# A change to a kernel

A Trainium2 kernel in Tile for eight cores. Each change is traced through the code before it is run; then its result is given, and at the end why.

## The inputs

From the reference program:

~~~python
kernel_name = 'mk_adaln_d2_jaxref_r8_30acf8'
~~~

The reference program's inputs, by name, type and shape, before any split over the cores:

~~~text
L0_attn_x: bfloat16 [4, 512, 256]
L0_attn_Wq: bfloat16 [256, 256]
L0_attn_Wk: bfloat16 [256, 256]
L0_attn_Wv: bfloat16 [256, 256]
L0_attn_Wo: bfloat16 [256, 256]
L0_attn_bo: bfloat16 [256]
L0_ffn_w_gate: bfloat16 [1024, 256]
L0_ffn_w_up: bfloat16 [1024, 256]
L0_ffn_w_down: bfloat16 [256, 1024]
L0_c: bfloat16 [4, 256]
L0_wmod: bfloat16 [256, 1536]
L1_attn_Wq: bfloat16 [1024, 256]
L1_attn_Wkv: bfloat16 [2048, 256]
L1_attn_q_scale: bfloat16 [128]
L1_attn_k_scale: bfloat16 [128]
L1_attn_Wg: bfloat16 [8, 256]
L1_attn_bg: bfloat16 [8]
L1_attn_Wo: bfloat16 [256, 1024]
L1_ffn_router_w: bfloat16 [8, 256]
L1_ffn_gate_up_proj: bfloat16 [8, 256, 1024]
L1_ffn_down_proj: bfloat16 [8, 512, 256]
L1_ffn_shared_gate_w: bfloat16 [256, 512]
L1_ffn_shared_up_w: bfloat16 [256, 512]
L1_ffn_shared_down_w: bfloat16 [512, 256]
L1_c: bfloat16 [4, 256]
L1_wmod: bfloat16 [256, 1536]
~~~

## The kernel

This version passes the check below. Parts that the changes do not touch are left out, as marked.

~~~python
from contextlib import ExitStack
import numpy as np
import ml_dtypes
from concourse import bass, mybir
from concourse.libnrt import (
    PhysicalAddress,
    get_dma_mask_from_physical,
    logical_to_physical_core_id,
)
from concourse.kernels.custom_comms.operand import DstId, remote_transfer
from concourse.kernels.custom_comms.mesh import tile_mesh_allgather_device
BF = mybir.dt.bfloat16
F32 = mybir.dt.float32
F32R = mybir.dt.float32r
HF = mybir.dt.float16
AF = mybir.ActivationFunctionType
ALU = mybir.AluOpType
AX = mybir.AxisListType
ET = mybir.EngineType
NEG = -1e30
I32 = mybir.dt.int32
GROUPS = [list(range(8))]
def input_shard_spec():
    ab = ("core_a", "core_b")
    return {
        "L0_attn_x": (ab, None, None),
        "L0_c": (ab, None),
        "L1_c": (ab, None),
        "L0_attn_Wq": (None, "hbm"),
        "L0_attn_Wk": (None, "hbm"),
        "L0_attn_Wv": (None, "hbm"),
    }
def _split3(v):
    bf = ml_dtypes.bfloat16
    v = v.astype(np.float32)
    a = v.astype(bf)
    r = v - a.astype(np.float32)
    b = r.astype(bf)
    c = (r - b.astype(np.float32)).astype(bf)
    return a, b, c
# ... lines 41 to 65 left out
def kernel(tc, ins, outs):
# ... lines 67 to 80 left out
    ):
        pools = {}
        def bank(nm, shape=(128, 512), dt=F32, tag="b"):
            return pools[tag].tile(list(shape), dt, name=nm, tag=tag)
        mid = bank
        stack = ExitStack()
        def phase(nm, **bufs):
            stack.close()
            for tag, n in bufs.items():
                pools[tag] = stack.enter_context(tc.psum_pool(name="p" + tag + nm, bufs=n))
        phase("a", b=2, t=1, o=1, f=2)
        x4 = S.tile([128, 4, 256], BF, name="x4", tag="tg2a")
# ... lines 93 to 97 left out
        c2 = S.tile([128, 2, 2], BF, name="c2")
        nc.scalar.dma_start(out=c2[:, 0, :], in_=ins["L0_c"][0, :].rearrange("(p t) -> p t", t=2))
        nc.scalar.dma_start(out=c2[:, 1, :], in_=ins["L1_c"][0, :].rearrange("(p t) -> p t", t=2))
        idall = S.tile([128, 130], F32, name="id32")
        id32 = idall[:, 0:128]
        wm0a = S.tile([128, 2, 512], BF, name="wm0a")
        wm0b = S.tile([128, 2, 1024], BF, name="wm0b", tag="tgva")
        wm1 = S.tile([128, 2, 1536], BF, name="wm1", tag="tg12a")
        def wm(L, t, m):
            if L:
                return wm1[:, t, 256 * m : 256 * m + 256]
            if m < 2:
                return wm0a[:, t, 256 * m : 256 * m + 256]
            return wm0b[:, t, 256 * m - 512 : 256 * m - 256]
        wm0 = ins["L0_wmod"][:, :].rearrange("(p t) f -> p t f", t=2)
        nc.sync.dma_start(out=wm0a[:], in_=wm0[:, :, 0:512])
        wqkv = S.tile([128, 3, 2, 128], BF, name="wqkv")
# ... lines 115 to 117 left out
        cb = S.tile([32, 1152], BF, name="cb", tag="tg3b")
        nc.sync.dma_start(out=cb[:], in_=cb_d[bass.ds(par, 1), :, :].rearrange("o p f -> p (o f)"))
        ca = S.tile([128, 896], BF, name="ca")
        nc.sync.dma_start(out=ca[:], in_=ca_d[bass.ds(par, 1), :, :].rearrange("o p f -> p (o f)"))
        nc.sync.dma_start(out=wm0b[:], in_=wm0[:, :, 512:1536])
        wo0 = S.tile([128, 2, 256], BF, name="wo0")
        nc.sync.dma_start(out=wo0[:], in_=ins["L0_attn_Wo"][:, :].rearrange("(s p) f -> p s f", s=2))
        bo = S.tile([128, 256], BF, name="bo")
        nc.sync.dma_start(out=bo[:], in_=ins["L0_attn_bo"][:].unsqueeze(0).to_broadcast([128, 256]))
        xw = S.tile([128, 3, 256], BF, name="xw")
# ... lines 128 to 132 left out
        gu_n = S.tile([128, 2, 4, 2, 256], BF, name="gu_n", tag="tg8a")
        for i, nm in enumerate(("L0_ffn_w_gate", "L0_ffn_w_up")):
            nc.sync.dma_start(out=gu_n[:, i], in_=ins[nm][:, :].rearrange("(k p t) d -> p k t d", p=128, t=2))
        wd_n = S.tile([128, 2, 1024], BF, name="wd_n", tag="tg4a")
        nc.sync.dma_start(out=wd_n[:], in_=ins["L0_ffn_w_down"][:, :].rearrange("(t p) h -> p t h", p=128))
        qkv_n = S.tile([128, 24, 256], BF, name="qkv_n", tag="tg12b")
        nc.sync.dma_start(out=qkv_n[:, 0:8], in_=ins["L1_attn_Wq"][:, :].rearrange("(h p) d -> p h d", p=128))
        nc.sync.dma_start(out=qkv_n[:, 8:24], in_=ins["L1_attn_Wkv"][:, :].rearrange("(h p) d -> p h d", p=128))
        wo_n = S.tile([128, 2, 1024], BF, name="wo_n", tag="tg4b")
        nc.sync.dma_start(out=wo_n[:], in_=ins["L1_attn_Wo"][:, :].rearrange("(t p) m -> p t m", p=128))
        rg_n = S.tile([16, 256], BF, name="rg_n")
        nc.sync.dma_start(out=rg_n[0:8, :], in_=ins["L1_attn_Wg"][:, :])
        nc.sync.dma_start(out=rg_n[8:16, :], in_=ins["L1_ffn_router_w"][:, :])
        bg = S.tile([128, 8], BF, name="bg")
        nc.sync.dma_start(out=bg[:], in_=ins["L1_attn_bg"][:].unsqueeze(0).to_broadcast([128, 8]))
        qks = S.tile([128, 2], BF, name="qks")
        nc.sync.dma_start(out=qks[:, 0:1], in_=ins["L1_attn_q_scale"][:].unsqueeze(1))
        nc.sync.dma_start(out=qks[:, 1:2], in_=ins["L1_attn_k_scale"][:].unsqueeze(1))
        nc.sync.dma_start(out=wm1[:], in_=ins["L1_wmod"][:, :].rearrange("(p t) f -> p t f", t=2))
        egl, edl = [None, None], [None, None]
        def load_expert(e):
            nc.sync.dma_start(
                out=egl[e // 6][:, e % 6], in_=ins["L1_ffn_gate_up_proj"][e].rearrange("(p t) f -> p t f", t=2)
            )
            nc.sync.dma_start(
                out=edl[e // 4][:, e % 4], in_=ins["L1_ffn_down_proj"][e].rearrange("(j p) f -> p j f", p=128)
            )
        egl[0] = S.tile([128, 6, 2, 1024], BF, name="egu0")
        edl[0] = S.tile([128, 4, 4, 256], BF, name="edn0")
# ... lines 162 to 167 left out
        mhalf = S.tile([128, 8], F32, name="mhalf")
        nc.vector.memset(mhalf[:], -0.5)
        mone = S.tile([128, 4], F32, name="mone")
        nc.gpsimd.memset(mone[:], -1.0)
        ones_b = S.tile([128, 128], BF, name="ones_b")
        nc.vector.memset(ones_b[:], 1.0)
        ones_r = S.tile([128, 2], F32R, name="ones_r")
        nc.vector.memset(ones_r[:].bitcast(F32), 1.0)
        modc, gat, rgat, scol = [None, None], [None, None], [None, None], [None, None]
        def silu_col(L):
            th = S.tile([128, 2], F32, name=f"th{L}")
            nc.scalar.activation(th[:], c2[:, L, :], AF.Tanh, scale=0.5)
            sc = S.tile([128, 2], F32, name=f"sc{L}")
            nc.vector.scalar_tensor_tensor(sc[:], th[:], 1.0, c2[:, L, :], ALU.add, ALU.mult)
            scb = S.tile([128, 2], HF, name=f"scb{L}")
            nc.vector.tensor_scalar(scb[:], sc[:], 0.5, None, ALU.mult)
            scol[L] = scb
        def modulation(L, m0, m1):
            mc = modc[L]
            n = m1 - m0
            pc = bank(f"pc{L}", (128, 12), tag="o" if m1 == 2 else "f")
            for i in range(n):
                for two in range(2):
# ... lines 191 to 198 left out
            def evac():
                nc.vector.tensor_copy(mc[:, m0:m1].rearrange("p a b -> p (a b)"), pc[:, 0 : 2 * n])
                for m in range(m0, m1):
                    if m in (1, 4):
                        eng = nc.vector if m1 == 2 else nc.gpsimd
                        eng.tensor_scalar(mc[:, m, :], mc[:, m, :], 1.0, None, ALU.add)
                if m1 == 6 and L == 0:
                    gate_cols(L)
            return evac
        gmt = [None, None]
        def gate_cols(L):
            g = modc[L][:].rearrange("p (a b) c -> p a b c", b=3)[:, :, 2, :]
            gm = S.tile([128, 2, 2, 2], F32, name=f"gm{L}")
            gmt[L] = gm
            hi = S.tile([128, 2, 2], F32, name=f"ghi{L}")
            lo = S.tile([128, 2, 2], F32, name=f"glo{L}")
            sg = S.tile([128, 2, 2], F32, name=f"gsgn{L}")
            P = nc.gpsimd
            P.tensor_scalar(hi[:], g, 0.25, None, ALU.max)
            P.tensor_scalar(lo[:], g, -0.25, None, ALU.min)
            P.tensor_scalar(sg[:], g, 0.0, 0.5, ALU.is_ge, ALU.mult)
            P.tensor_scalar(sg[:], sg[:], -0.25, None, ALU.add)
            P.tensor_tensor(hi[:], hi[:], lo[:], ALU.add)
            P.tensor_tensor(gm[:, 0], hi[:], sg[:], ALU.add)
            P.tensor_tensor(
                gm[:, 1].rearrange("p a b -> p (a b)"), gm[:, 0].rearrange("p a b -> p (a b)"), mone[:], ALU.pow
            )
            gd = nc.dram_tensor(f"gate_rows{L}", [4, 256], F32)
            nc.gpsimd.dma_start(
                out=gd[:, :].rearrange("k (p u) -> p k u", u=2), in_=gm[:].rearrange("p i a u -> p (i a) u")
            )
            gt = S.tile([128, 2, 2, 256], F32, name=f"gt{L}")
            nc.gpsimd.dma_start(
                out=gt[:].rearrange("p i a c -> p (i a c)"),
                in_=gd[:, :].rearrange("k c -> (k c)").unsqueeze(0).to_broadcast([128, 1024]),
            )
            gat[L], rgat[L] = gt[:, 0], gt[:, 1]
        for L in range(2):
            modc[L] = S.tile([128, 6, 2], F32, name=f"mc{L}")
        def rsqrt(out, x, nm, shape):
            t1 = S.tile(shape, F32, name=nm + "t1")
            t2 = S.tile(shape, F32, name=nm + "t2")
            V = nc.vector
            steps = [
                lambda: V.tensor_scalar(out.bitcast(I32), x.bitcast(I32), -0.5, float(0x5F3759DF), ALU.mult, ALU.add)
            ]
            for _ in range(2):
                steps.append(lambda: V.scalar_tensor_tensor(t1[:], out, -0.5, out, ALU.mult, ALU.mult))
                steps.append(lambda: V.tensor_tensor(t2[:], t1[:], x, ALU.mult))
                steps.append(lambda: V.scalar_tensor_tensor(out, t2[:], 1.5, out, ALU.add, ALU.mult))
            return steps
        def layernorm_T(nm, tiles, emit, cols, pair=False, wide=False, after_stats=None, before_emit=None):
            n = len(tiles)
            st = S.tile([128, n, 6], F32, name=nm + "st")
            mv = S.tile([128, n, 2], F32, name=nm + "mv")
            if any(P < 128 for _, P in tiles):
                nc.gpsimd.memset(mv[:], 1.0)
            for i, (ap, P) in enumerate(tiles):
                nc.vector.bn_stats(st[0:P, i, :], ap)
                nc.vector.bn_aggr(mv[0:P, i, :], st[0:P, i, :])
            if after_stats:
                after_stats()
            ve = S.tile([128, n], F32, name=nm + "ve")
            nc.vector.tensor_scalar(ve[:], mv[:, :, 1], 1e-5, None, ALU.add)
            rs = S.tile([128, n], F32, name=nm + "rs")
            nc.gpsimd.tensor_tensor(rs[:], ve[:], mhalf[:, 0:n], ALU.pow)
            nmr = S.tile([128, n], F32, name=nm + "nmr")
            nc.vector.scalar_tensor_tensor(nmr[:], mv[:, :, 0], -1.0, rs[:], ALU.mult, ALU.mult)
            total = sum(P for _, P in tiles)
            if pair:
                pts = [mid(nm + "pt", (128, 512))]
            else:
                pts = [bank(nm + "pt", tag="f" if wide else "b") for _ in range(2)]
            for i, (ap, P) in enumerate(tiles):
                xn = R.tile([128, 256], BF if pair else F32, name=nm + "xn", tag="xn", bufs=3)
                if i % 2:
                    nc.scalar.activation(
                        xn[0:P, :], ap, AF.Identity, bias=nmr[0:P, i : i + 1], scale=rs[0:P, i : i + 1]
                    )
                else:
                    nc.vector.tensor_scalar(
                        xn[0:P, :], ap, mv[0:P, i, 0:1], rs[0:P, i : i + 1], ALU.subtract, ALU.mult
                    )
                dst = slice(cols[i], cols[i] + P)
                if pair:
                    nc.tensor.transpose(pts[0][:, dst], xn[0:P, :].bitcast(F32), id32[0:P, 0:P])
                else:
                    xv = xn[0:P, :].rearrange("p (q u) -> p q u", u=2)
                    for two in range(2):
                        nc.tensor.transpose(pts[two][:, dst], xv[:, :, two], id32[0:P, 0:P])
            if before_emit:
                before_emit()
            if pair:
                pv = pts[0][:, 0:total].bitcast(BF).rearrange("p (t u) -> p t u", u=2)
                emit(0, pv[:, :, 0])
                emit(1, pv[:, :, 1])
            else:
                emit(0, pts[0][:, 0:total])
                emit(1, pts[1][:, 0:total])
        def mod_dve(out, src, mc, s_i, c_i, two):
            nc.vector.tensor_scalar(
                out, src, mc[:, c_i, two : two + 1], mc[:, s_i, two : two + 1], ALU.mult, ALU.add
            )
        def mod_act(out, src, mc, s_i, c_i, two):
            nc.scalar.activation(
                out, src, AF.Identity, bias=mc[:, s_i, two : two + 1], scale=mc[:, c_i, two : two + 1]
            )
        def mod_into(hT, mc, s_i, c_i):
            def emit(two, src):
                n = src.shape[-1]
                (mod_dve, mod_act)[two](hT[:, two, 0:n], src, mc, s_i, c_i, two)
            return emit
        hT = S.tile([128, 2, 2, 512], BF, name="hT", tag="tg_woT")
        h32 = [None, None]
        def emit_a0(two, src):
            h32[two] = R.tile([128, 512], F32, name="h32", tag="r2k", bufs=6)
            if two == 0:
                mod_dve(h32[0][:], src, modc[0], 0, 1, two)
                return
            mod_act(h32[1][:], src, modc[0], 0, 1, two)
            nc.scalar.copy(hT[:, 0, 0, :], h32[0][:])
            nc.vector.tensor_copy(hT[:, 0, 1, :], h32[1][:])
            nc.vector.tensor_tensor(hT[:, 1, 0, :], h32[0][:], hT[:, 0, 0, :], ALU.subtract)
            nc.gpsimd.tensor_tensor(hT[:, 1, 1, :], h32[1][:], hT[:, 0, 1, :], ALU.subtract)
            silu_col(1)
        wz = S.tile([128, 512], BF, name="wz", tag="tgx1")
        nc.vector.memset(wz[:], 0.0)
        def warm_pe(n, tag="b"):
            pwm = bank("pwm", tag=tag)
            for k in range(n):
                nc.tensor.matmul(pwm[:], ones_b[:], wz[:], start=True, stop=True, skip_group_check=True)
        wpad = S.tile([128, 2, 2, 8, 64], BF, name="wpad", tag="tg2c")
        nc.vector.memset(wpad[:], 0.0)
        man = ExitStack()
        man.enter_context(tc.manual_schedule(engines={ET.PE, ET.Activation, ET.DVE}))
        warm_pe(16)
        def a0_after():
            silu_col(0)
            for qk in range(2):
                for two in range(2):
                    src = wqkv[:, qk, two, :].rearrange("p (l d) -> p l d", d=16)
                    nc.scalar.activation(
                        wpad[:, qk, two, :, 0:48].rearrange("p l (r d) -> p l r d", d=16),
                        src.unsqueeze(2).to_broadcast([128, 8, 3, 16]), AF.Copy, scale=1.0 if qk else 0.25,
                    )
        def a0_before():
            modulation(0, 0, 2)()
        layernorm_T(
            "a0", [(x4[:, t, :], 128) for t in range(4)], emit_a0, [0, 128, 256, 384], wide=True,
            after_stats=a0_after, before_emit=a0_before,
        )
        QK = S.tile([128, 4, 2, 512], BF, name="QK", tag="tgQK")
        warm_pe(5)
        def proj_pair(p):
            pq = [None, None]
            for qk in (1, 0):
                pq[qk] = bank("pq", tag="f")
                for n4, (hl, two) in enumerate(((0, 1), (0, 0), (1, 0), (1, 1))):
                    nc.tensor.matmul(
# ... lines 358 to 362 left out
                    )
                sel = 640 + 128 * p if qk else 512
                nc.tensor.matmul(pq[qk][:], cb[0:32, sel : sel + 128], cb[0:32, 0:512], start=False, stop=True)
            for qk in (1, 0):
                hi = R.tile([128, 512], BF, name="hi", tag="hi", bufs=2)
                nc.scalar.copy(hi[:], pq[qk][:])
                nc.vector.scalar_tensor_tensor(
                    QK[:, p, qk, :], hi[:], idall[:, 128 + qk : 129 + qk], pq[qk][:], ALU.mult, ALU.add
                )
        vhl = S.tile([128, 4, 8, 33], BF, name="vhl", tag="tgsgu")
        nc.gpsimd.memset(vhl[:, :, :, 32:33], 1.0)
        def proj_v():
            pv_ = bank("pv", (128, 4, 128), tag="f")
            for t in range(4):
                for two in range(2):
                    for hl in range(2):
                        nc.tensor.matmul(
                            pv_[:, t, :], hT[:, hl, two, 128 * t : 128 * t + 128], wqkv[:, 2, two, :],
                            start=(two == 0 and hl == 0), stop=(two == 1 and hl == 1),
                        )
            pvv = pv_[:].rearrange("p t (l d) -> p t l d", d=16)
            nc.scalar.copy(vhl[:, :, :, 0:16], pvv)
            nc.vector.tensor_tensor(vhl[:, :, :, 16:32], pvv, vhl[:, :, :, 0:16], ALU.subtract)
        fill = []
        pools["ftag"] = "f"
        def pair_T(nm, blocks, n):
            out = S.tile([128, n, 2, 128], BF, name=nm, tag="tg_" + nm)
            def group(b0):
                m = min(4, n - b0)
                pt = bank("ptw", (128, 4, 2, 128), BF, tag=pools["ftag"])
                for b in range(m):
                    src = blocks[b0 + b].rearrange("p (q u) -> p q u", u=2)
                    for two in range(2):
                        nc.tensor.transpose(pt[:, b, two, :], src[:, :, two], idb)
                copy = nc.scalar.copy if pools["ftag"] == "f" else nc.vector.tensor_copy
                return lambda: copy(out[:, b0 : b0 + m], pt[:, 0:m])
            for b0 in range(0, n, 4):
                fill.append(lambda b0=b0: group(b0))
            return out
        guT = pair_T("guT", [gu_n[:, i, k, t, :] for i in range(2) for k in range(4) for t in range(2)], 16)
        wdT = pair_T("wdT", [wd_n[:, t, 256 * k : 256 * k + 256] for k in range(4) for t in range(2)], 8)
        early, fill = fill, []
        qkvT = pair_T("qkvT", [qkv_n[:, h, :] for h in range(24)], 24)
        woT = S.tile([128, 8, 256], BF, name="woT", tag="tg_woT")
        def wo_fill(t):
            pt = bank("ptwo", (128, 8, 128), BF, tag=pools["ftag"])
            for h in range(8):
                nc.tensor.transpose(pt[:, h, :], wo_n[:, t, 128 * h : 128 * h + 128], idb)
            return lambda: nc.scalar.copy(woT[:, :, 128 * t : 128 * t + 128], pt[:])
        fill.append(lambda: wo_fill(0))
        fill.append(lambda: wo_fill(1))
        rgT = S.tile([128, 16, 2], BF, name="rgT")
        def rg_fill():
            prg = bank("prg", (128, 16), tag=pools["ftag"])
            nc.tensor.transpose(prg[:, 0:16], rg_n[:, :].bitcast(F32), id32[0:16, 0:16])
            return lambda: nc.vector.tensor_copy(rgT[:].rearrange("p a b -> p (a b)").bitcast(F32), prg[:, 0:16])
        late, g = fill, early
        fill = [lambda: modulation(0, 2, 6)] + g + [lambda: modulation(1, 0, 6), rg_fill]
        ctxp = S.tile([128, 576, 2], BF, name="ctxp")
        nc.gpsimd.memset(ctxp[:, 0:64, :], 0.0)
        units = [(qt, [a, a + 1]) for qt in (3, 2) for a in (0, 2, 4, 6)]
        units += [(qt, [a, a + 2, a + 1, a + 3]) for qt in (1, 0) for a in (0, 4)]
        st_ps, st_p, st_pt, st_po, st_nm = {}, {}, {}, {}, {}
        def stage_scores(u):
            qt, hl = units[u]
            nh, n, q0 = len(hl), 128 * (qt + 1), 128 * qt
            ps = bank("ps", (128, 1024))[:].rearrange("p (h n) -> p h n", h=nh)
            half = nh // 2
            for b in range(2):
# ... lines 432 to 443 left out
            nm = R.tile([128, 4], F32, name="nm", tag="nm", bufs=3)
            nc.vector.tensor_reduce(nm[:, 0:nh], ps[:, :, 0:n], AX.X, ALU.max, negate=True)
            st_nm[u] = nm
            st_p[u] = R.tile([128, 1024], HF, name="P", tag="r2k", bufs=6)
            return ps
        def stage_exp(u, ps):
            qt, hl = units[u]
            n = 128 * (qt + 1)
            for i in range(len(hl)):
                nc.scalar.activation(
                    st_p[u][:, n * i : n * i + n], ps[:, i, 0:n], AF.Exp, bias=st_nm[u][:, i : i + 1]
                )
        def stage_transpose(u):
            qt, hl = units[u]
            nb = (qt + 1) * len(hl)
            pt = pools["t"].tile([128, 8, 128], HF, name="pt", tag="t")
            pT = R.tile([128, 8, 128], HF, name="pTa", tag="r2k", bufs=6)
            for b in range(nb):
                nc.tensor.transpose(pt[:, b, :], st_p[u][:, 128 * b : 128 * b + 128], idh)
            nc.vector.tensor_copy(pT[:, 0:nb], pt[:, 0:nb])
            st_pt[u] = pT
        def stage_pv(u):
# ... lines 466 to 468 left out
            if first:
                st_po[qt] = pools["o"].tile([128, 8, 33], F32, name="po", tag="o")
            po = st_po[qt]
            for i, l in enumerate(hl):
                for kt in range(nk):
                    nc.tensor.matmul(
                        po[:, l, :], st_pt[u][:, i * nk + kt, :], vhl[:, kt, l, :],
                        start=(first and i == 0 and kt == 0), stop=(kt == nk - 1), skip_group_check=True,
                    )
            if 7 not in hl:
                return []
            cx = R.tile([128, 8, 16], F32, name="cx", tag="cx")
            def divide():
                ri = R.tile([128, 8], F32, name="ri", tag="ri")
                nc.vector.reciprocal(ri[:], po[:, :, 32])
                ct = R.tile([128, 8, 32], F32, name="ct", tag="ct")
                nc.vector.tensor_tensor(
                    ct[:], po[:, :, 0:32], ri[:].unsqueeze(2).to_broadcast([128, 8, 32]), ALU.mult
                )
                nc.vector.tensor_tensor(cx[:], ct[:, :, 0:16], ct[:, :, 16:32], ALU.add)
            c0 = 64 + 128 * qt
            pcx = []
            def turn():
                pcx.append(bank("pcx", (128, 128), tag="f"))
                nc.tensor.transpose(pcx[0][:], cx[:].rearrange("p a b -> p (a b)"), id32)
            def store():
                nc.scalar.copy(ctxp[:, c0 : c0 + 128, 0], pcx[0][:])
                nc.vector.tensor_tensor(
                    ctxp[:, c0 : c0 + 128, 1], pcx[0][:], ctxp[:, c0 : c0 + 128, 0], ALU.subtract
                )
            divide()
            return [turn, store]
        TT = [(0, 128, 64), (1, 128, 192), (2, 64, 0)]
        x1 = S.tile([128, 3, 256], F32, name="x1", tag="tgx1")
        tmpx = S.tile([128, 256], F32, name="tmpx", tag="tgbog")
        xb = S.tile([128, 3, 256], F32, name="xb", tag="tg3")
        def add_base(psum_ap, base_ap, P):
            nc.tensor.matmul(psum_ap, id32[0:P, 0:P], base_ap, start=True, stop=False, skip_group_check=True)
# ... lines 507 to 511 left out
        for k in range(nu + 2):
# ... lines 513 to 516 left out
            if k == 6:
                for i, P, _ in TT:
                    nc.gpsimd.tensor_tensor(tmpx[0:P, :], xw[0:P, i, :], rgat[0][0:P, 0, :], ALU.mult)
                    nc.gpsimd.tensor_tensor(xb[0:P, i, :], tmpx[0:P, :], bo[0:P, :], ALU.add)
            if k < nu:
                stage_exp(k, st_ps[k])
# ... lines 523 to 529 left out
            if k >= 2:
                for f in [q.pop(0) for q in fin if q]:
                    f()
                fin.append(stage_pv(k - 2))
            if fill and k >= 2:
                evac = fill.pop(0)()
        while any(fin):
            for f in [q.pop(0) for q in fin if q]:
                f()
        pyx = bank("py", (128, 1024))
        for i, P, _ in TT:
            nc.tensor.matmul(
                pyx[0:P, 256 * i : 256 * i + 256], id32[0:P, 0:P], xb[0:P, i, :],
                start=(i != 1), stop=False, skip_group_check=True,
            )
        fill += late[:6]
        while fill:
            if evac:
                evac()
            evac = fill.pop(0)()
        evac()
        warm_pe(4)
        ctxr = S.tile([128, 2, 320, 2], BF, name="ctxr")
        with tc.collective(replica_groups=GROUPS, shared_outs=[ctxr[:]], sems=1, stream="pair") as cc:
            for arm in tc.SwitchCoreId([ET.Pool]):
                me = arm.logical % 8
                base = arm.logical - me
                sp = me % 2
                transfers, taken = [], 0
                for r in (me, me ^ 1):
                    ph = logical_to_physical_core_id(base + r, arm.node_id_4, trn_type="TRN2")
# ... lines 561 to 577 left out
        gate_cols(1)
        for i, P, c0 in TT:
            py = pyx[:, 256 * i : 256 * i + 256]
            for s in range(2):
                for hl in range(2):
                    nc.tensor.matmul(
                        py[0:P, :], ctxr[:, s, c0 : c0 + P, hl], wo0[:, s, :],
                        start=False, stop=(s == 1 and hl == 1), skip_group_check=True,
                    )
        for i, P, c0 in TT:
            nc.vector.tensor_tensor(
                x1[0:P, i, :], pyx[0:P, 256 * i : 256 * i + 256], gat[0][0:P, 0, :], ALU.mult
            )
        for f in late[6:]:
            f()()
        man.close()
        phase("b", b=8)
        pools["ftag"] = "b"
        sgu = S.tile([128, 2, 2, 512], BF, name="sgu", tag="tgsgu")
        nc.sync.dma_start(out=sgu[:, 0], in_=ins["L1_ffn_shared_gate_w"][:, :].rearrange("(p t) f -> p t f", t=2))
        nc.sync.dma_start(out=sgu[:, 1], in_=ins["L1_ffn_shared_up_w"][:, :].rearrange("(p t) f -> p t f", t=2))
        sdn = S.tile([128, 4, 256], BF, name="sdn", tag="tg2a")
        nc.sync.dma_start(out=sdn[:], in_=ins["L1_ffn_shared_down_w"][:, :].rearrange("(j p) f -> p j f", p=128))
        egl[1] = S.tile([128, 2, 2, 1024], BF, name="egu1", tag="tgQK")
        edl[1] = S.tile([128, 4, 4, 256], BF, name="edn1", tag="tg8a")
        for e in range(4, 8):
            load_expert(e)
        COLS = [0, 128, 256]
        h2T = S.tile([128, 2, 320], BF, name="h2T")
        layernorm_T("f0", [(x1[0:P, i, :], P) for i, P, _ in TT], mod_into(h2T, modc[0], 3, 4), COLS, pair=True)
        junk = S.tile([128, 4], F32, name="junk")
        nc.scalar.activation(junk[0:64, 0:1], x1[0:64, 2, 0:1], AF.Silu)
        gT = S.tile([128, 8, 320], BF, name="gT", tag="tg5a")
        for j in range(8):
# ... lines 612 to 618 left out
            si = R.tile([128, 320], BF, name="si", tag="si", bufs=2)
# ... lines 620 to 622 left out
        x2 = S.tile([128, 3, 256], F32, name="x2", tag="tg3b")
        x1g = S.tile([128, 3, 256], F32, name="x1g", tag="tg3")
        for i, P, _ in TT:
            nc.gpsimd.tensor_tensor(x1g[0:P, i, :], x1[0:P, i, :], rgat[0][0:P, 1, :], ALU.mult)
        pyl = []
        for i, P, _ in TT:
            pyl.append(bank("py2", (128, 256)))
            add_base(pyl[i][0:P, :], x1g[0:P, i, :], P)
        for i, P, _ in TT:
            py = pyl[i]
            for j in range(8):
                for t in range(2):
                    nc.tensor.matmul(
                        py[0:P, 128 * t : 128 * t + 128],
                        gT[:, j, COLS[i] : COLS[i] + P],
                        wdT[:, 2 * (j // 2) + t, j % 2, :],
                        start=False, stop=(j == 7), skip_group_check=True,
                    )
            nc.vector.tensor_tensor(x2[0:P, i, :], py[0:P, :], gat[0][0:P, 1, :], ALU.mult)
        h3T = S.tile([128, 2, 384], HF, name="h3T", tag="tg2c")
        nc.gpsimd.memset(h3T[:, :, 320:384], 0.0)
        layernorm_T("a1", [(x2[0:P, i, :], P) for i, P, _ in TT], mod_into(h3T, modc[1], 0, 1), [64, 192, 0])
        man.enter_context(tc.manual_schedule(engines={ET.PE, ET.Activation, ET.DVE}))
        x2g = S.tile([128, 2, 256], F32, name="x2g", tag="tgx1")
        for i in range(2):
            nc.gpsimd.tensor_tensor(x2g[:, i, :], x2[:, i, :], rgat[1][:, 0, :], ALU.mult)
        qT = S.tile([128, 8, 256], HF, name="qT", tag="tg4a")
        kT = S.tile([128, 8, 384], HF, name="kT", tag="tg12a")
        sqk = S.tile([128, 1], F32, name="sqk")
        nc.gpsimd.tensor_tensor(sqk[:], qks[:, 0:1], qks[:, 1:2], ALU.mult)
        ksq = S.tile([128, 3, 8, 128], F32, name="ksq", tag="tg12b")
        nk01 = S.tile([128, 2, 8], F32, name="nk01")
        rk01 = S.tile([128, 2, 8], F32, name="rk01")
        nk2 = S.tile([128, 8], F32, name="nk2")
        rk2 = S.tile([128, 8], F32, name="rk2")
        nq = S.tile([128, 2, 8], F32, name="nq")
        rq8 = S.tile([128, 2, 8], F32, name="rq8")
        va = S.tile([128, 3, 8, 128], HF, name="va", tag="tgva")
        def project(nm, w0, kt):
            pk = [bank(nm) for _ in range(2)]
            for hb in range(2):
                for two in range(2):
                    nc.tensor.matmul(
                        pk[hb][:],
                        h3T[:, two, 128 * kt : 128 * kt + 128],
                        qkvT[:, w0 + 4 * hb : w0 + 4 + 4 * hb, two, :],
                        start=(two == 0), stop=(two == 1),
                    )
            return [x[:].rearrange("p (h d) -> p h d", d=128) for x in pk]
        pkl = {}
        def k_square(kt):
            P = 64 if kt == 2 else 128
            pkl[kt] = project("pk", 8, kt)
            for hb in range(2):
                sl = ksq[0:P, kt, 4 * hb : 4 * hb + 4]
                nc.scalar.activation(sl, pkl[kt][hb][0:P], AF.Square)
        def k_sums(kt):
            P = 64 if kt == 2 else 128
            for hb in range(2):
                sl = ksq[0:P, kt, 4 * hb : 4 * hb + 4]
                if kt < 2:
                    nc.vector.tensor_reduce(nk01[:, kt, 4 * hb : 4 * hb + 4], sl, AX.X, ALU.add)
                else:
                    nc.vector.tensor_reduce(nk2[0:P, 4 * hb : 4 * hb + 4], sl, AX.X, ALU.add)
        def k_normal(kt):
            P = 64 if kt == 2 else 128
            kn = R.tile([128, 8, 128], HF, name="kn", tag="r2k", bufs=6)
            pt = []
            def half(hb):
                r = rk01[:, kt, 4 * hb : 4 * hb + 4] if kt < 2 else rk2[0:P, 4 * hb : 4 * hb + 4]
                nc.vector.tensor_tensor(
                    kn[0:P, 4 * hb : 4 * hb + 4], pkl[kt][hb][0:P],
                    r.unsqueeze(2).to_broadcast([P, 4, 128]), ALU.mult,
                )
                if not pt:
                    pt.append(bank("ptk", (128, 8, 128), HF))
                for h in range(4 * hb, 4 * hb + 4):
                    nc.tensor.transpose(pt[0][:, h, 0:P], kn[0:P, h, :], idh[0:P, 0:P])
                if hb == 1:
                    nc.scalar.copy(kT[:, :, 128 * kt : 128 * kt + P], pt[0][:, :, 0:P])
            return [lambda: half(0), lambda: half(1)]
        def v_tile(kt):
            pv = project("pvb", 16, kt)
            for hb in range(2):
                nc.scalar.copy(va[:, kt, 4 * hb : 4 * hb + 4], pv[hb])
        pssl = []
        def q_pair(h0):
            pq = bank("pq1", (128, 2, 256))
            for hq in range(2):
                for two in range(2):
                    nc.tensor.matmul(
                        pq[:, hq, :], qkvT[:, h0 + hq, two, :], h3T[:, two, 64:320],
                        start=(two == 0), stop=(two == 1),
                    )
            sq = R.tile([128, 2, 256], F32R, name="sq", tag="r2k", bufs=6)
            nc.scalar.activation(sq[:], pq[:], AF.Square)
            dst = qT[:, h0 : h0 + 2, :]
            if h0 >= 4:
                nc.scalar.activation(dst, pq[:], AF.Copy, scale=sqk[:, 0:1])
                return sq, None
            return sq, lambda: nc.vector.tensor_scalar(dst, pq[:], sqk[:, 0:1], None, ALU.mult)
        def q_sums(h0, sq):
            if not pssl:
                pssl.append(bank("pss", (128, 2, 8, 2)))
            for h2 in range(2):
                for i in range(2):
                    nc.tensor.matmul(
                        pssl[0][:, i, h0 + h2, :], sq[:, h2, 128 * i : 128 * i + 128], ones_r[:],
                        start=True, stop=True, skip_group_check=True,
                    )
        def interleave(a, b):
            a, b = list(a), list(b)
            while a or b:
                for z in (a, b):
                    if z:
                        z.pop(0)()
        V = nc.vector
        k_square(0)
        k_sums(0)
        k_square(1)
        k_sums(1)
        sqs, qe = [], []
        for h0 in (0, 2):
            sq, ev = q_pair(h0)
            sqs.append(sq)
            qe.append(ev)
        V.tensor_scalar(nk01[:], nk01[:], 1e-24, None, ALU.max)
        st = rsqrt(rk01[:], nk01[:], "rk01", [128, 2, 8])
        interleave(st[:3], qe)
        q_sums(0, sqs[0])
        for h0 in (4, 6):
            sqs.append(q_pair(h0)[0])
        for f in st[3:]:
            f()
        for i in (1, 2, 3):
            q_sums(2 * i, sqs[i])
        k_square(2)
        st = [lambda: V.tensor_scalar(nq[:], pssl[0][:, :, :, 0], 1.0 / 64, 1e-24 / 64, ALU.mult, ALU.max)]
        st += rsqrt(rq8[:], nq[:], "rq8", [128, 2, 8])
        kn0 = k_normal(0) + k_normal(1)
        kn0[0]()
        kn0[1]()
        interleave(st, kn0[2:])
        v_tile(0)
        k_sums(2)
        nc.gpsimd.tensor_scalar(nk2[0:64], nk2[0:64], 1e-24, None, ALU.max)
        nc.gpsimd.tensor_tensor(rk2[0:64], nk2[0:64], mhalf[0:64], ALU.pow)
        gsig = S.tile([128, 2, 8], F32, name="gsig")
        def out_gates():
            pgt = mid("pgt", (128, 2, 8))
            for i in range(2):
                for two in range(2):
                    nc.tensor.matmul(
                        pgt[:, i, :], h3T[:, two, 64 + 128 * i : 192 + 128 * i], rgT[:, 0:8, two],
                        start=(two == 0), stop=(two == 1), skip_group_check=True,
                    )
            gz = S.tile([128, 2, 8], F32, name="gz")
            nc.vector.tensor_tensor(gz[:], pgt[:], bg[:].unsqueeze(1).to_broadcast([128, 2, 8]), ALU.add)
            nc.scalar.activation(gsig[:], gz[:], AF.Tanh, scale=0.5)
            nc.vector.tensor_scalar(gsig[:], gsig[:], 1.0, 0.5, ALU.add, ALU.mult)
        x3 = S.tile([128, 2, 256], F32, name="x3", tag="tg3")
        asum = S.tile([128, 2, 8], F32, name="asum")
        pa, oT, st_pt1 = [None, None], [None, None], {}
        for i in range(2):
            pa[i] = R.tile([128, 8, 256], HF, name="pa", tag="pT", bufs=2)
            nc.gpsimd.memset(pa[i][:, :, 192:256], 0.0)
        def a_scores(u):
            i, hp = divmod(u, 4)
            k0, h0 = 128 * i, 2 * hp
            ps = bank("ps1", (128, 2, 192))
            nc.tensor.matmul(
                ps[:], idb, mask1[i][:, 0:192].unsqueeze(1).to_broadcast([128, 2, 192]),
                start=True, stop=False, skip_group_check=True,
            )
            for hq in range(2):
                nc.tensor.matmul(
                    ps[:, hq, :], qT[:, h0 + hq, k0 : k0 + 128], kT[:, h0 + hq, k0 : k0 + 192],
                    start=False, stop=True, skip_group_check=True,
                )
            nm = R.tile([128, 2], F32, name="nm1", tag="nm1", bufs=3)
            nc.vector.tensor_reduce(nm[:], ps[:], AX.X, ALU.max, negate=True)
            nb = R.tile([128, 2], F32, name="nb1", tag="nb1", bufs=3)
            nc.vector.tensor_tensor(nb[:], nm[:], rq8[:, i, h0 : h0 + 2], ALU.mult)
            return ps, nb
        def a_exp(u, ps, nb):
            i, hp = divmod(u, 4)
            h0 = 2 * hp
            for hq in range(2):
                nc.scalar.activation(
                    pa[i][:, h0 + hq, 0:192], ps[:, hq, :], AF.Exp,
                    bias=nb[:, hq : hq + 1], scale=rq8[:, i, h0 + hq : h0 + hq + 1],
                    accum_out=asum[:, i, h0 + hq : h0 + hq + 1],
                )
        def a_norm(u):
            i, hp = divmod(u, 4)
            h0 = 2 * hp
            rr = R.tile([128, 2], F32, name="rr1", tag="rr1", bufs=3)
            nc.vector.reciprocal(rr[:], asum[:, i, h0 : h0 + 2])
            nc.vector.tensor_tensor(rr[:], rr[:], gsig[:, i, h0 : h0 + 2], ALU.mult)
            for hq in range(2):
                dst = pa[i][:, h0 + hq, 0:192]
                eng = nc.vector if hq or u > 5 else nc.gpsimd
                eng.tensor_scalar(dst, dst, rr[:, hq : hq + 1], None, ALU.mult)
        def a_transpose(u):
            i, hp = divmod(u, 4)
            pt = bank("pt1", (128, 2, 2, 128), HF)
            for hq in range(2):
                for ch in range(2):
                    nc.tensor.transpose(
                        pt[:, hq, ch, :], pa[i][:, 2 * hp + hq, 128 * ch : 128 * ch + 128], idh
                    )
            pT = R.tile([128, 2, 2, 128], HF, name="pT1", tag="r2k", bufs=6)
            nc.vector.tensor_copy(pT[:], pt[:])
            st_pt1[u] = pT
        pyl = []
        def a_out(u):
            i, hp = divmod(u, 4)
            for h in (2 * hp, 2 * hp + 1):
                nc.tensor.matmul(
                    pyl[i][:], oT[i][:, h, :], woT[:, h, :], start=False, stop=(h == 7), skip_group_check=True
                )
            if hp == 3:
                nc.vector.tensor_tensor(x3[:, i, :], pyl[i][:], gat[1][:, 0, :], ALU.mult)
        def a_pv(u):
            if u > 0:
# ... lines 848 to 852 left out
            if hp == 0:
                oT[i] = R.tile([128, 8, 128], HF, name="oT", tag="r2k", bufs=6)
                pyl.append(bank("py3", (128, 256)))
                add_base(pyl[i][:], x2g[:, i, :], 128)
            po = bank("po1", (128, 2, 128))
            for hq in range(2):
                for ch in range(2):
                    nc.tensor.matmul(
                        po[:, hq, :], va[:, i + ch, 2 * hp + hq, :], pT[:, hq, ch, :],
                        start=(hq == 0 and ch == 0), stop=(ch == 1), skip_group_check=True,
                    )
            nc.scalar.copy(oT[i][:, 2 * hp : 2 * hp + 2, :], po[:])
        st_a = {0: a_scores(0)}
        out_gates()
        for u in range(12):
            if u + 1 < 8:
                st_a[u + 1] = a_scores(u + 1)
            if u < 8:
                a_exp(u, *st_a[u])
            if u == 0:
                v_tile(1)
            if u == 1:
                for f in k_normal(2):
                    f()
                v_tile(2)
            if 0 <= u - 1 < 8:
                a_norm(u - 1)
            if 0 <= u - 2 < 8:
                a_transpose(u - 2)
            if 0 <= u - 3 < 8:
                a_pv(u - 3)
        a_pv(8)
        man.close()
        seln = S.tile([128, 8, 128], BF, name="seln")
        nc.gpsimd.memset(seln[:], 0.0)
        for h in range(8):
            nc.gpsimd.tensor_copy(seln[:, h, :], idb[:, h : h + 1].to_broadcast([128, 128]))
        h4T = S.tile([128, 2, 256], HF, name="h4T")
        h4F = S.tile([128, 2, 256], F32, name="h4F", tag="tg2d")
        def emit_f1(two, src):
            if two == 0:
                mod_dve(h4F[:, 0, :], src, modc[1], 3, 4, 0)
                return
            mod_act(h4F[:, 1, :], src, modc[1], 3, 4, 1)
            nc.vector.tensor_copy(h4T[:, 0, :], h4F[:, 0, :])
            nc.scalar.copy(h4T[:, 1, :], h4F[:, 1, :])
        layernorm_T("f1", [(x3[:, i, :], 128) for i in range(2)], emit_f1, [0, 128])
        nc.scalar.activation(junk[:, 2:3], x3[:, 1, 0:1], AF.Silu)
        rt32 = S.tile([128, 2, 8], F32, name="rt32")
        nc.gpsimd.tensor_copy(rt32[:], rgT[:, 8:16, :].rearrange("p e u -> p u e"))
        plg = mid("plg", (128, 2, 8))
        for i in range(2):
            for two in range(2):
                nc.tensor.matmul(
                    plg[:, i, :], h4F[:, two, 128 * i : 128 * i + 128], rt32[:, two, :],
                    start=(two == 0), stop=(two == 1), skip_group_check=True,
                )
        hs = S.tile([128, 4, 256], BF, name="hs", tag="tgx1")
        for j in range(4):
# ... lines 912 to 918 left out
            si = R.tile([128, 256], BF, name="sis", tag="si", bufs=2)
            nc.scalar.activation(si[:], pgs[:, 0, :], AF.Silu)
            nc.vector.tensor_tensor(hs[:, j, :], pgs[:, 1, :], si[:], ALU.mult)
        lg = S.tile([128, 2, 8], F32, name="lg")
        nc.vector.tensor_copy(lg[:], plg[:])
        mx = S.tile([128, 2], F32, name="mx")
        nc.vector.tensor_reduce(mx[:], lg[:], AX.X, ALU.max)
        sgm = S.tile([128, 2], F32, name="sgm")
        nc.scalar.activation(sgm[:], mx[:], AF.Tanh, scale=0.5)
        nc.vector.tensor_scalar(sgm[:], sgm[:], 1.0, 0.5, ALU.add, ALU.mult)
        oh = S.tile([128, 2, 2, 8], F32, name="oh")
        eq = S.tile([128, 2, 8], F32, name="eq")
        cum = S.tile([128, 2, 8], F32, name="cum")
# ... lines 932 to 942 left out
        ohT = S.tile([128, 2, 256], HF, name="ohT")
        nc.gpsimd.memset(ohT[:], 0.0)
        nc.vector.tensor_copy(ohT[0:8].rearrange("p a b -> p (a b)"), poh[0:8, :])
        psc = mid("psc", (128, 256))
        nc.tensor.matmul(psc[:], ones_b[:], ohT[:, 1, :], start=True, stop=True)
        xs = S.tile([128, 2, 256], HF, name="xs", tag="tgmpad")
        for two in range(2):
            nc.vector.tensor_tensor(xs[:, two, :], psc[:], h4T[:, two, :], ALU.mult)
        msk = S.tile([128, 8, 256], BF, name="msk", tag="tg4b")
        xe = S.tile([128, 8, 2, 256], HF, name="xe", tag="tg_guT")
# ... lines 953 to 959 left out
        hr = S.tile([128, 4, 256], BF, name="hr", tag="tg3b")
        he3 = S.tile([128, 3, 8, 256], BF, name="he3", tag="tg12b")
        he1 = S.tile([128, 8, 256], BF, name="he1", tag="tg5a")
        he = [he3[:, 0], he3[:, 1], he3[:, 2], he1[:]]
        for j in range(4):
            pge = mid("pge", (128, 2, 256))
            for i in range(2):
                for e in range(8):
                    for two in range(2):
                        f0 = 512 * i + 128 * j
                        nc.tensor.matmul(
                            pge[:, i, :], egl[e // 6][:, e % 6, two, f0 : f0 + 128], xe[:, e, two, :],
                            start=(e == 0 and two == 0), stop=(e == 7 and two == 1), skip_group_check=True,
                        )
            si = R.tile([128, 256], BF, name="sie", tag="si", bufs=2)
            nc.scalar.activation(si[:], pge[:, 0, :], AF.Silu)
            nc.vector.tensor_tensor(hr[:, j, :], pge[:, 1, :], si[:], ALU.mult)
            for e in range(8):
                eng = nc.vector if e % 2 else nc.gpsimd
                eng.tensor_tensor(he[j][:, e, :], hr[:, j, :], msk[:, e, :], ALU.mult)
        ob = S.tile([128, 2, 256], BF, name="ob", tag="tgbog")
        x3g = S.tile([128, 2, 256], F32, name="x3g", tag="tgx3g")
# ... lines 982 to 995 left out
        allo = S.tile([128, 8, 512], BF, name="allo", tag="tg_qkvT")
# ... lines 997 to 1004 left out
~~~

## The check

Each version is built for the chip and then run in the instruction-level simulator with its race detector on. The run must end, and the outputs must be finite and agree with the reference within bounds. A version can fail by a data race, a semaphore race, a deadlock, NaN or inf, wrong values, a read of memory that it has not written, or a refusal by the build. The simulator fills memory that was never written with NaN and refuses most reads of bytes that still belong to an earlier tile. Tile gives a tile its slot at its first write; tiles of one tag take their slots in the order in which the code first writes them, while other ready work may be reordered; a deadlock over slots is found when the kernel is built.

## Change 1, to the kernel above

~~~diff
--- before.py
+++ after.py
@@ -224,11 +224,12 @@
                 gm[:, 1].rearrange("p a b -> p (a b)"), gm[:, 0].rearrange("p a b -> p (a b)"), mone[:], ALU.pow
             )
             gd = nc.dram_tensor(f"gate_rows{L}", [4, 256], F32)
-            nc.gpsimd.dma_start(
+            q = nc.sync if L else nc.gpsimd
+            q.dma_start(
                 out=gd[:, :].rearrange("k (p u) -> p k u", u=2), in_=gm[:].rearrange("p i a u -> p (i a) u")
             )
             gt = S.tile([128, 2, 2, 256], F32, name=f"gt{L}")
-            nc.gpsimd.dma_start(
+            q.dma_start(
                 out=gt[:].rearrange("p i a c -> p (i a c)"),
                 in_=gd[:, :].rearrange("k c -> (k c)").unsqueeze(0).to_broadcast([128, 1024]),
             )
@@ -321,7 +322,7 @@
             nc.vector.tensor_tensor(hT[:, 1, 0, :], h32[0][:], hT[:, 0, 0, :], ALU.subtract)
             nc.gpsimd.tensor_tensor(hT[:, 1, 1, :], h32[1][:], hT[:, 0, 1, :], ALU.subtract)
             silu_col(1)
-        wz = S.tile([128, 512], BF, name="wz", tag="tgx1")
+        wz = S.tile([128, 512], BF, name="wz")
         nc.vector.memset(wz[:], 0.0)
         def warm_pe(n, tag="b"):
             pwm = bank("pwm", tag=tag)
@@ -389,12 +390,12 @@
             out = S.tile([128, n, 2, 128], BF, name=nm, tag="tg_" + nm)
             def group(b0):
                 m = min(4, n - b0)
-                pt = bank("ptw", (128, 4, 2, 128), BF, tag=pools["ftag"])
+                pt = bank("ptw", (128, 4, 2, 128), BF, tag="f")
                 for b in range(m):
                     src = blocks[b0 + b].rearrange("p (q u) -> p q u", u=2)
                     for two in range(2):
                         nc.tensor.transpose(pt[:, b, two, :], src[:, :, two], idb)
-                copy = nc.scalar.copy if pools["ftag"] == "f" else nc.vector.tensor_copy
+                copy = nc.vector.tensor_copy if b0 % 8 and pools["ftag"] == "v" else nc.scalar.copy
                 return lambda: copy(out[:, b0 : b0 + m], pt[:, 0:m])
             for b0 in range(0, n, 4):
                 fill.append(lambda b0=b0: group(b0))
@@ -405,7 +406,7 @@
         qkvT = pair_T("qkvT", [qkv_n[:, h, :] for h in range(24)], 24)
         woT = S.tile([128, 8, 256], BF, name="woT", tag="tg_woT")
         def wo_fill(t):
-            pt = bank("ptwo", (128, 8, 128), BF, tag=pools["ftag"])
+            pt = bank("ptwo", (128, 8, 128), BF, tag="f")
             for h in range(8):
                 nc.tensor.transpose(pt[:, h, :], wo_n[:, t, 128 * h : 128 * h + 128], idb)
             return lambda: nc.scalar.copy(woT[:, :, 128 * t : 128 * t + 128], pt[:])
@@ -413,7 +414,7 @@
         fill.append(lambda: wo_fill(1))
         rgT = S.tile([128, 16, 2], BF, name="rgT")
         def rg_fill():
-            prg = bank("prg", (128, 16), tag=pools["ftag"])
+            prg = bank("prg", (128, 16), tag="f")
             nc.tensor.transpose(prg[:, 0:16], rg_n[:, :].bitcast(F32), id32[0:16, 0:16])
             return lambda: nc.vector.tensor_copy(rgT[:].rearrange("p a b -> p (a b)").bitcast(F32), prg[:, 0:16])
         late, g = fill, early
@@ -542,13 +543,15 @@
                 pyx[0:P, 256 * i : 256 * i + 256], id32[0:P, 0:P], xb[0:P, i, :],
                 start=(i != 1), stop=False, skip_group_check=True,
             )
-        fill += late[:6]
+        pools["ftag"] = "v"
+        fill += late[:5]
         while fill:
             if evac:
                 evac()
             evac = fill.pop(0)()
         evac()
-        warm_pe(4)
+        pools["ftag"] = "f"
+        warm_pe(2)
         ctxr = S.tile([128, 2, 320, 2], BF, name="ctxr")
         with tc.collective(replica_groups=GROUPS, shared_outs=[ctxr[:]], sems=1, stream="pair") as cc:
             for arm in tc.SwitchCoreId([ET.Pool]):
@@ -588,11 +591,10 @@
             nc.vector.tensor_tensor(
                 x1[0:P, i, :], pyx[0:P, 256 * i : 256 * i + 256], gat[0][0:P, 0, :], ALU.mult
             )
-        for f in late[6:]:
+        for f in late[5:]:
             f()()
         man.close()
         phase("b", b=8)
-        pools["ftag"] = "b"
         sgu = S.tile([128, 2, 2, 512], BF, name="sgu", tag="tgsgu")
         nc.sync.dma_start(out=sgu[:, 0], in_=ins["L1_ffn_shared_gate_w"][:, :].rearrange("(p t) f -> p t f", t=2))
         nc.sync.dma_start(out=sgu[:, 1], in_=ins["L1_ffn_shared_up_w"][:, :].rearrange("(p t) f -> p t f", t=2))
@@ -641,7 +643,7 @@
             nc.vector.tensor_tensor(x2[0:P, i, :], py[0:P, :], gat[0][0:P, 1, :], ALU.mult)
         h3T = S.tile([128, 2, 384], HF, name="h3T", tag="tg2c")
         nc.gpsimd.memset(h3T[:, :, 320:384], 0.0)
-        layernorm_T("a1", [(x2[0:P, i, :], P) for i, P, _ in TT], mod_into(h3T, modc[1], 0, 1), [64, 192, 0])
+        layernorm_T("a1", [(x2[0:P, i, :], P) for i, P, _ in TT], mod_into(h3T, modc[1], 0, 1), [64, 192, 0], after_stats=lambda: warm_pe(12))
         man.enter_context(tc.manual_schedule(engines={ET.PE, ET.Activation, ET.DVE}))
         x2g = S.tile([128, 2, 256], F32, name="x2g", tag="tgx1")
         for i in range(2):
@@ -756,17 +758,12 @@
             f()
         for i in (1, 2, 3):
             q_sums(2 * i, sqs[i])
-        k_square(2)
         st = [lambda: V.tensor_scalar(nq[:], pssl[0][:, :, :, 0], 1.0 / 64, 1e-24 / 64, ALU.mult, ALU.max)]
         st += rsqrt(rq8[:], nq[:], "rq8", [128, 2, 8])
         kn0 = k_normal(0) + k_normal(1)
         kn0[0]()
         kn0[1]()
         interleave(st, kn0[2:])
-        v_tile(0)
-        k_sums(2)
-        nc.gpsimd.tensor_scalar(nk2[0:64], nk2[0:64], 1e-24, None, ALU.max)
-        nc.gpsimd.tensor_tensor(rk2[0:64], nk2[0:64], mhalf[0:64], ALU.pow)
         gsig = S.tile([128, 2, 8], F32, name="gsig")
         def out_gates():
             pgt = mid("pgt", (128, 2, 8))
@@ -869,9 +866,14 @@
                 st_a[u + 1] = a_scores(u + 1)
             if u < 8:
                 a_exp(u, *st_a[u])
-            if u == 0:
-                v_tile(1)
+            if u < 2:
+                v_tile(u)
             if u == 1:
+                k_square(2)
+                k_sums(2)
+                nc.gpsimd.tensor_scalar(nk2[0:64], nk2[0:64], 1e-24, None, ALU.max)
+                nc.gpsimd.tensor_tensor(rk2[0:64], nk2[0:64], mhalf[0:64], ALU.pow)
+            if u == 2:
                 for f in k_normal(2):
                     f()
                 v_tile(2)
@@ -896,7 +898,7 @@
             mod_act(h4F[:, 1, :], src, modc[1], 3, 4, 1)
             nc.vector.tensor_copy(h4T[:, 0, :], h4F[:, 0, :])
             nc.scalar.copy(h4T[:, 1, :], h4F[:, 1, :])
-        layernorm_T("f1", [(x3[:, i, :], 128) for i in range(2)], emit_f1, [0, 128])
+        layernorm_T("f1", [(x3[:, i, :], 128) for i in range(2)], emit_f1, [0, 128], after_stats=lambda: warm_pe(12))
         nc.scalar.activation(junk[:, 2:3], x3[:, 1, 0:1], AF.Silu)
         rt32 = S.tile([128, 2, 8], F32, name="rt32")
         nc.gpsimd.tensor_copy(rt32[:], rgT[:, 8:16, :].rearrange("p e u -> p u e"))
~~~

### Trace

1. The hunks, in order.
   - `gate_cols`: both DMAs through `gate_rows{L}` move to `nc.sync` when L is 1.
   - `wz`: leaves tag `tgx1` for its own tag (512 × 2 = 1024 B per partition).
   - `pair_T`, `wo_fill`, `rg_fill`: PSUM tag fixed at "f". The copy engine is DVE when `b0 % 8` is nonzero and `ftag` is "v", else ScalarE.
   - Tail of attention 0: `ftag` is "v" for `late[:5]`, then "f"; `warm_pe(2)` replaces `warm_pe(4)`; `late[5:]` runs after x1; the "b" setting goes.
   - `layernorm_T` a1 and f1: `warm_pe(12)` as `after_stats`.
   - Attention 1: `k_square(2)`, `k_sums(2)` and the rk2 pair move to u == 1, `v_tile(0)` to u == 0, `k_normal(2)` and `v_tile(2)` to u == 2.

2. `gate_cols(1)`. Does SP have a legal transfer, and is the read of `gd` behind its write? The write has 128 × 4 runs of two fp32, no cast and no accumulate. The source broadcast has the form that `bo` already uses on `nc.sync`. The Trainium skill's DMA page says that one queue does not order a DMA that reads behind one that writes; a completion semaphore must. Both calls name the same `gd`, an ordinary access pattern on a tensor of the kernel, so the read-after-write is a dependency that Tile turns into a semaphore wait, whatever the issuing queue. The `gm` input is written on Pool and read on SP, another tracked pair. L = 0 still uses Pool. SP is outside the manual engines, and nothing `gm` needs comes from a later SP load. The gate is read only much later, first by `x2g` and x3.

3. `wz`. It is written once by `nc.vector.memset(wz[:], 0.0)` before the manual block. Under the old tag, x1 takes over its slot, so the warm_pe in a1 and f1 would read a lost tile; with its own tag no later tile claims the bytes. `tgx1` now goes x1, x2g, hs; its size remains x1's 3072 B. Growth is 1 KiB, and the total is not formed here. `ones_b` has no tag either.

4. Tags of the late fills. "f" exists only in phase "a" (b=2 at two banks, t=1, o=1, f=2: 4+1+1+2 = 8 banks). Is any fill executed after `phase("b", b=8)`? `late` holds six qkvT groups (b0 = 0, 4, 8, 12, 16, 20) and two wo fills, 8 entries. `late[:5]` covers b0 0 to 16; `late[5:]` is b0 = 20, wo 0, wo 1, all before `man.close()` and the phase change. The `fill` list has 1 + 6 + 1 + 1 = 9 entries and 12 pops in the loop (12 units, k from 2 to 13), so rg_fill is done there. No lookup of "f" or "v" reaches `pools` later: `ftag` only picks the copy engine now.

5. Slots and banks in that tail. A `ptw` tile is 4·2·128·2 B = 2 KiB, one bank. The while loop calls the previous `evac()` before the next group, so two f slots suffice: slot 0 for b0 = 0, slot 1 for b0 = 4, and so on. Evacuations are ACT (0), DVE (4), ACT (8), DVE (12), ACT (16). Each reads its own bank, and both engines may read PSUM in 16 bits at aligned addresses; the output is SBUF. The last `evac()` is followed by `warm_pe(2)`, whose `pwm` takes the b slot that `pyx` does not hold. The three remaining `f()()` calls transpose then copy at once; for b0 = 20 ScalarE is selected since `ftag` is "f".

6. Does qkvT's last group arrive before its readers, and does qkv_n survive? qkv_n shares `tg12b` with ksq, whose first write is in `k_square(0)`, after all groups in code. The projections also come after. woT takes over hT's slot; hT's readers, `emit_a0`, proj_pair and proj_v, come earlier.

7. `warm_pe(12)` in a1. Tag "b" now has 8 one-bank slots. First-write order is py2 ×3, pwm, then the two `pt` banks; six at most from there, besides earlier tiles that drain through their own readers. pwm has 12 matmuls with start=True into one private bank and no reader; its release hangs on PE alone. Nothing depends on its contents. In f1 the same holds after `a_pv(8)` and `man.close()`. Neither is inside the manual block.

8. Now the moved attention work, which is in code order on PE, ACT and DVE. Is kT complete when read? `a_scores(u)` reads kT columns k0 to k0+192. For u = 0..3 these are 0..191, from `k_normal(0)` and `(1)` before the loop. For u = 4 they are 128..319, and `a_scores(4)` is issued in trip u = 3. `k_normal(2)` writes 256..319 in trip u = 2. It is one trip earlier.

9. va: `a_pv(u)` is issued in trip u + 3. `a_pv(0)` in trip 3 reads va 0 and 1, from trips 0 and 1. `a_pv(4)` in trip 7 reads va 1 and 2; tile 2 is written in trip 2. All 128 partitions of va[2] come from h3T columns 256..383, with 320..383 zeroed by the memset, so no NaN rows meet zero weights. Lines of a_pv are left out; the visible `va[:, i + ch, ...]` decides this.

10. rk2: trip 1 writes `ksq[0:64, 2]` on ACT, reduces both halves into `nk2[0:64]` on DVE, then Pool clamps and raises to `rk2[0:64]`. Trip 2's `half` multiplies `rk2[0:P]` with P = 64. `pkl[2]` is set by `k_square(2)` in trip 1, before its use. Could Pool hang behind `a_norm(1)`? That Pool op needs DVE's `rr` from after `k_normal(2)`, while the rk2 operations need only earlier DVE work; the scheduler's order respects dependencies, so it cannot put the former in front and wait forever.

11. PSUM slots in manual order, the deadlock question. Before the loop: pk 2 + 2, pq1 for 0 and 2, pss: 7. The next two pq1 tiles take the eighth slot and a freed one: pq1 0 and 2 need their Square, in `q_pair`, and the DVE evacuation, in `interleave(st[:3], qe)`, both ahead. Removing `k_square(2)` after the `q_sums` calls takes two pk banks off what follows them before the loop. In trip 1: ps1[1], ps1[2], pvb ×2, pk ×2; ps1[1] and pvb drain on earlier ACT work. In trip 2: ps1[3] joins ps1[2] and pk ×2, then ptk, pvb ×2, pt1: 8 at the outside, with ps1[2], pk, ptk and pvb all released by instructions already issued. In trip 3: ps1[4], py3 and po1 find these free. No first write waits on a later PE instruction.

12. `r2k` (6 slots): kn(2) comes in trip 2 ahead of pT1[0], and dies at its transposes. Later oT0, oT1 and two or so pT1 tiles are live, below six. The order of tile calls matches the order of first writes.

13. Weighing: no fault found. The riskiest access is kT's third block read by `a_scores(4)` in trip 3, closed by `if u == 2:` running `k_normal(2)` a trip earlier; next is `wz` in the late warm-ups, closed by its own tag. What stays open is the space total with 1 KiB more. Forecast: it should pass.

Verdict before the run: it passes the check (chance of passing: 87 in 100).

### Result

The version passed the check.

## Why change 1 passed

A near version deadlocked:

~~~text
concourse.bass_interp.DeadlockException: Deadlock detected!
Tile allo_2623 (needed by I-2626, InstRemoteDMABroadcastHostgenTriggerAnt from custom_comms/mesh.py::135) is waiting for a slot of tag 'tg_qkvT' of pool 'work' (bufs=1); all of that tag's slots are held by qkvT_285.
Tile x1_290 (needed by I-1491, InstTensorTensor from kernel.py::591) is waiting for a slot of tag 'tgx1' of pool 'work' (bufs=1); all of that tag's slots are held by wz_182.
If the tiles on a line above must be live at the same time, raise bufs= for their tag or give some of them another tag.
[cut]
~~~

From that version to this one:

~~~diff
--- before.py
+++ after.py
@@ -323,5 +323,5 @@
             nc.gpsimd.tensor_tensor(hT[:, 1, 1, :], h32[1][:], hT[:, 0, 1, :], ALU.subtract)
             silu_col(1)
-        wz = S.tile([128, 512], BF, name="wz", tag="tgx1")
+        wz = S.tile([128, 512], BF, name="wz")
         nc.vector.memset(wz[:], 0.0)
         def warm_pe(n, tag="b"):
~~~

The easiest place to break is the slot of `tgx1`. x1 uses that tag, and Tile frees a slot only when every access of the tile holding it is done.

The kernel before the change could keep wz there: its last `warm_pe` came before x1's first write. This change adds `after_stats=lambda: warm_pe(12)` to the a1 and f1 layernorms, so wz is read after x1.

With `tag="tgx1"` that closes a cycle. x1 waits for wz's slot. In a1, wz's reader writes a `pwm` tile of PSUM tag "b", whose first write comes in code order behind the `py2` tiles. Those begin with `add_base` on x1g, and x1g is computed from x1.

The message says just this: `Tile x1_290 ... is waiting for a slot of tag 'tgx1'`, all held by `wz_182`. The other line, allo waiting for qkvT, is likely a consequence, since qkvT's readers sit behind x1. `wz = S.tile([128, 512], BF, name="wz")` removes the shared slot for 1024 B per partition.

The deciding rule, release after the last access with code-ordered first writes per tag, comes from the stated check and the message.

On a chip. No chip run of this version is shown, and a pass in the simulator leaves that open.

The trace in hindsight. The forecast was right. Step 3 decided it: wz gets its own tag because warm-ups now follow x1. Its mechanism is false: "the warm_pe in a1 and f1 would read a lost tile". Under the old tag wz keeps its slot until those reads, so x1 never gets it and the build deadlocks, as the message shows. Step 13 ranks wz only second, behind kT. Step 9 leaned on left-out lines of a_pv, and step 4 took `nu`, whose definition is left out, to be the unit count. The space total left open in steps 3 and 13 is settled: the build fitted the extra 1 KiB.

To carry over. When a change adds later reads of an old constant tile, check whether a tile sharing its tag is first written before those reads and whether the reads depend on that tile; if both hold and the tag has one slot, the build deadlocks.
